# A change to a kernel

A Trainium2 kernel in Tile for eight cores. Each change is traced through the code before it is run; then its result is given, and at the end why.

## The reference

~~~python
import numpy as np
import jax
import jax.numpy as jnp
def _softmax(x, axis=-1):
    return jax.nn.softmax(x, axis=axis)
def _gelu(x):
    return jax.nn.gelu(x, approximate=True)
def _silu(x):
    return jax.nn.silu(x)
def _sigmoid(x):
    return jax.nn.sigmoid(x)
def _layernorm(x, axis=-1, eps=1e-05):
    m = jnp.mean(x, axis=axis, keepdims=True)
    v = jnp.var(x, axis=axis, keepdims=True)
    return (x - m) / jnp.sqrt(v + eps)
def _scatter_add(tgt, idx, src, axis=0):
    return tgt.at[idx].add(src)
def _segment_sum(src, seg, n):
    return jax.ops.segment_sum(src, seg, n)
kernel_name = 'mk_adj_preln_d1_adj_r2_91aaea'
def setup_float32(seed: int=0):
    np.random.seed(seed)
    _w = jnp.asarray
    def _rec_inputs():
        import jax
        import jax.numpy as jnp
        _gk = jax.random.key(0)
        x = 7.22e-05 + 1 * jax.random.normal(jax.random.fold_in(_gk, 1), (32, 256, 128), jnp.float32)
        _w = (1.0 + jnp.arange(256, dtype=jnp.float32)) ** (-0.5)
        _w = _w / _w.mean()
        _pij = jnp.clip(0.0078125 * _w[:, None] * _w[None, :], 0.0, 1.0)
        _a = jax.random.uniform(jax.random.fold_in(_gk, 2), (32, 256, 256)) < _pij
        _a = jnp.logical_or(_a, jnp.swapaxes(_a, -1, -2))
        _a = jnp.logical_or(_a, jnp.eye(256, dtype=bool))
        _af = _a.astype(jnp.float32)
        adj = _af
        return (x, adj)
    x, adj = _rec_inputs()
    def _L0_gnn_setup():
        import jax, jax.numpy as jnp
        import numpy as np
        from jax import lax
        DIM = 128
        EPS = 1e-05
        def _bn(h, g, b, m, v):
            scale = g / jnp.sqrt(v + EPS)
            return h * scale[None, :, None] + (b - m * scale)[None, :, None]
        def _conv1d(h, w, pad):
            return lax.conv_general_dilated(h, w, window_strides=(1,), padding=[(pad, pad)], dimension_numbers=('NCH', 'OIH', 'NCH'))
        key = jax.random.key(0)
        ks = jax.random.split(key, 16)
        bs, n, d = (16, 1024, DIM)
        s = 0.05
        return {'x': jax.random.normal(ks[0], (bs, n, d), jnp.float32), 'mask': jnp.ones((bs, n, n), jnp.float32), 'w_se': jax.random.normal(ks[1], (3, d), jnp.float32) * s, 'b_se': jnp.zeros((3,), jnp.float32), 'conv1_w': jax.random.normal(ks[2], (d, d, 1), jnp.float32) * s, 'bn1_g': jnp.ones((d,), jnp.float32), 'bn1_b': jnp.zeros((d,), jnp.float32), 'bn1_m': jnp.zeros((d,), jnp.float32), 'bn1_v': jnp.ones((d,), jnp.float32), 'conv2_w': jax.random.normal(ks[3], (d, d, 17), jnp.float32) * s, 'bn2_g': jnp.ones((d,), jnp.float32), 'bn2_b': jnp.zeros((d,), jnp.float32), 'bn2_m': jnp.zeros((d,), jnp.float32), 'bn2_v': jnp.ones((d,), jnp.float32), 'w_msg': jax.random.normal(ks[4], (d, d), jnp.float32) * s, 'b_msg': jnp.zeros((d,), jnp.float32), 'w_ih': jax.random.normal(ks[5], (3 * d, 2 * d), jnp.float32) * s, 'b_ih': jnp.zeros((3 * d,), jnp.float32), 'w_hh': jax.random.normal(ks[6], (3 * d, d), jnp.float32) * s, 'b_hh': jnp.zeros((3 * d,), jnp.float32)}
    _L0_gnn_all = _L0_gnn_setup()
    _L0_gnn_in = {k: v for k, v in _L0_gnn_all.items() if k in ('w_se', 'b_se', 'conv1_w', 'bn1_g', 'bn1_b', 'bn1_m', 'bn1_v', 'conv2_w', 'bn2_g', 'bn2_b', 'bn2_m', 'bn2_v', 'w_msg', 'b_msg', 'w_ih', 'b_ih', 'w_hh', 'b_hh')}
    del _L0_gnn_all
    return {'x': x, 'adj': adj, 'L0_gnn_w_se': _L0_gnn_in['w_se'], 'L0_gnn_b_se': _L0_gnn_in['b_se'], 'L0_gnn_conv1_w': _L0_gnn_in['conv1_w'], 'L0_gnn_bn1_g': _L0_gnn_in['bn1_g'], 'L0_gnn_bn1_b': _L0_gnn_in['bn1_b'], 'L0_gnn_bn1_m': _L0_gnn_in['bn1_m'], 'L0_gnn_bn1_v': _L0_gnn_in['bn1_v'], 'L0_gnn_conv2_w': _L0_gnn_in['conv2_w'], 'L0_gnn_bn2_g': _L0_gnn_in['bn2_g'], 'L0_gnn_bn2_b': _L0_gnn_in['bn2_b'], 'L0_gnn_bn2_m': _L0_gnn_in['bn2_m'], 'L0_gnn_bn2_v': _L0_gnn_in['bn2_v'], 'L0_gnn_w_msg': _L0_gnn_in['w_msg'], 'L0_gnn_b_msg': _L0_gnn_in['b_msg'], 'L0_gnn_w_ih': _L0_gnn_in['w_ih'], 'L0_gnn_b_ih': _L0_gnn_in['b_ih'], 'L0_gnn_w_hh': _L0_gnn_in['w_hh'], 'L0_gnn_b_hh': _L0_gnn_in['b_hh']}
def reference_float32(x, adj, L0_gnn_w_se, L0_gnn_b_se, L0_gnn_conv1_w, L0_gnn_bn1_g, L0_gnn_bn1_b, L0_gnn_bn1_m, L0_gnn_bn1_v, L0_gnn_conv2_w, L0_gnn_bn2_g, L0_gnn_bn2_b, L0_gnn_bn2_m, L0_gnn_bn2_v, L0_gnn_w_msg, L0_gnn_b_msg, L0_gnn_w_ih, L0_gnn_b_ih, L0_gnn_w_hh, L0_gnn_b_hh):
    import jax
    import jax.numpy as jnp
    def _L0_gnn_ref(x, mask, w_se, b_se, conv1_w, bn1_g, bn1_b, bn1_m, bn1_v, conv2_w, bn2_g, bn2_b, bn2_m, bn2_v, w_msg, b_msg, w_ih, b_ih, w_hh, b_hh):
        import jax, jax.numpy as jnp
        import numpy as np
        from jax import lax
        DIM = 128
        EPS = 1e-05
        def _bn(h, g, b, m, v):
            scale = g / jnp.sqrt(v + EPS)
            return h * scale[None, :, None] + (b - m * scale)[None, :, None]
        def _conv1d(h, w, pad):
            return lax.conv_general_dilated(h, w, window_strides=(1,), padding=[(pad, pad)], dimension_numbers=('NCH', 'OIH', 'NCH'))
        d = x.shape[-1]
        xc = jnp.transpose(x, (0, 2, 1))
        h = _bn(_conv1d(xc, conv1_w, 0), bn1_g, bn1_b, bn1_m, bn1_v)
        h = jax.nn.relu(h)
        h = _bn(_conv1d(h, conv2_w, 8), bn2_g, bn2_b, bn2_m, bn2_v)
        x_conv = jnp.transpose(jax.nn.relu(h + xc), (0, 2, 1))
        s = x @ w_se.T + b_se
        sq = jnp.sum(s * s, axis=-1)
        dist = sq[:, :, None] + sq[:, None, :] - 2.0 * jnp.einsum('bnd,bmd->bnm', s, s)
        A = jnp.exp(-dist) * mask
        msg = jax.nn.relu(x @ w_msg.T + b_msg)
        x_nmp = jnp.einsum('bnm,bmd->bnd', A, msg)
        x_in = jnp.concatenate([x_conv, x_nmp], axis=-1)
        gi = x_in @ w_ih.T + b_ih
        gh = x @ w_hh.T + b_hh
        gi_r, gi_z, gi_n = (gi[..., :d], gi[..., d:2 * d], gi[..., 2 * d:])
        gh_r, gh_z, gh_n = (gh[..., :d], gh[..., d:2 * d], gh[..., 2 * d:])
        r = jax.nn.sigmoid(gi_r + gh_r)
        z = jax.nn.sigmoid(gi_z + gh_z)
        nn_ = jnp.tanh(gi_n + r * gh_n)
        return (1.0 - z) * nn_ + z * x
    h = jnp.maximum(_layernorm(x, axis=-1), 0.0)
    x = x + _L0_gnn_ref(h, adj, L0_gnn_w_se, L0_gnn_b_se, L0_gnn_conv1_w, L0_gnn_bn1_g, L0_gnn_bn1_b, L0_gnn_bn1_m, L0_gnn_bn1_v, L0_gnn_conv2_w, L0_gnn_bn2_g, L0_gnn_bn2_b, L0_gnn_bn2_m, L0_gnn_bn2_v, L0_gnn_w_msg, L0_gnn_b_msg, L0_gnn_w_ih, L0_gnn_b_ih, L0_gnn_w_hh, L0_gnn_b_hh)
    return x
_drawn_inputs = setup_float32
def setup_float32(seed=0):
    import zlib
    import numpy as np
    out = dict(_drawn_inputs(seed))
    spreads = {'L0_gnn_b_se': (0.0, 0.8),
     'L0_gnn_bn1_g': (1.0, 0.6),
     'L0_gnn_bn1_b': (0.0, 0.344),
     'L0_gnn_bn1_m': (0.0, 0.338),
     'L0_gnn_bn1_v': (1.0, 0.6),
     'L0_gnn_bn2_g': (1.0, 0.6),
     'L0_gnn_bn2_b': (0.0, 0.531),
     'L0_gnn_bn2_m': (0.0, 0.512),
     'L0_gnn_bn2_v': (1.0, 0.6),
     'L0_gnn_b_msg': (0.0, 0.1),
     'L0_gnn_b_ih': (0.0, 0.1),
     'L0_gnn_b_hh': (0.0, 0.341)}
    factors = {}
    for name, (base, spread) in spreads.items():
        noise = np.random.default_rng([zlib.crc32(name.encode()), seed]).standard_normal(out[name].shape)
        drawn = base * np.exp(spread * noise) if base else spread * noise
        out[name] = jnp.asarray(drawn.astype(out[name].dtype))
    for name, factor in factors.items():
        out[name] = (out[name] * factor).astype(out[name].dtype)
    return out
def setup_inputs():
    return {k: jnp.asarray(v).astype(jnp.bfloat16) for k, v in setup_float32(0).items()}
def reference(**inputs):
    out = reference_float32(**{k: v.astype(jnp.float32) for k, v in inputs.items()})
    return jax.tree.map(lambda v: v.astype(jnp.bfloat16), out)
~~~

## The kernel

This version passes the check below. Lines that stand in the diff are not repeated here, as marked.

~~~python
# ... lines 1 to 5 stand in the diff
N_CORES = 8
BF = mybir.dt.bfloat16
F32 = mybir.dt.float32
ACT = mybir.ActivationFunctionType
ALU = mybir.AluOpType
EPS = 1e-5
# ... lines 12 to 17 stand in the diff
def kernel(tc, ins, outs):
# ... lines 19 to 24 stand in the diff
        if t is None:
            return ap[:].rearrange("(p o) -> p o", o=1)
# ... lines 27 to 301 stand in the diff
                    def phys(r):
# ... lines 303 to 330 stand in the diff
~~~

## The check

Each version is built for the chip and then run in the instruction-level simulator with its race detector on. The run must end, and the outputs must be finite and agree with the reference within bounds. A version can fail by a data race, a semaphore race, a deadlock, NaN or inf, wrong values, a read of memory that it has not written, or a refusal by the build. The simulator fills memory that was never written with NaN and refuses most reads of bytes that still belong to an earlier tile. Tile gives a tile its slot at its first write; tiles of one tag take their slots in the order in which the code first writes them, while other ready work may be reordered; a deadlock over slots is found when the kernel is built.

## Change 1, to the kernel above

~~~diff
--- before.py
+++ after.py
@@ -1,5 +1,3 @@
-import concourse.bass as bass
-import concourse.tile as tile
 from concourse import mybir
 from concourse.libnrt import logical_to_physical_core_id, PhysicalAddress
 from concourse.replica_groups import get_dma_mask_from_physical
@@ -12,6 +10,7 @@
 NG = 4
 PADW = 272
 TAPS = 17
+ZW = 32
 W8 = ("core_a", "core_b", "hbm")
 def input_shard_spec():
     return {"x": (W8, None, None), "adj": (W8, None, None)}
@@ -19,6 +18,7 @@
     nc = tc.nc
     out = outs[0]
     x, adj = ins["x"], ins["adj"]
+    PE, A, V, G, S = nc.tensor, nc.scalar, nc.vector, nc.gpsimd, nc.sync
     def inp(name):
         return ins["L0_gnn_" + name]
     def col(ap, t=None):
@@ -27,275 +27,336 @@
         return ap[:].rearrange("(t p) -> p t", p=128)
     with (
         tc.sbuf_pool(name="const", bufs=1) as const,
-        tc.sbuf_pool(name="work", bufs=2) as work,
-        tc.psum_pool(name="trp", bufs=3) as trp,
-        tc.psum_pool(name="mmp", bufs=5) as mmp,
+        tc.psum_pool(name="psum", bufs=8) as psum,
+        tc.manual_schedule(),
     ):
-        ident = const.tile([128, 128], BF, name="ident")
-        hident = const.tile([128, 128], BF, name="hident")
-        ones = const.tile([1, 128], BF, name="ones")
-        x_nat = const.tile([128, NG, 2, 128], BF, name="x_nat")
-        adj_nat = const.tile([128, NG, 2, 256], BF, name="adj_nat")
-        w2n = const.tile([128, 128, TAPS], BF, name="w2n")
-        w2s = const.tile([128, 128, TAPS], BF, name="w2s")
-        w2t = const.tile([128, TAPS, 128], BF, name="w2t")
-        wsm = const.tile([128, 2, 128], BF, name="wsm")
-        wse = const.tile([3, 128], BF, name="wse")
-        wsmt = const.tile([128, 3, 128], BF, name="wsmt")
-        wih = const.tile([128, 3, 256], BF, name="wih")
-        whh = const.tile([128, 3, 128], BF, name="whh")
-        wiht = const.tile([128, 6, 128], BF, name="wiht")
-        whht = const.tile([128, 3, 128], BF, name="whht")
-        bn = const.tile([128, 4, 2], BF, name="bn")
-        bsd = const.tile([128, 2], F32, name="bsd")
-        bsc = const.tile([128, 2], F32, name="bsc")
-        bsh = const.tile([128, 2], F32, name="bsh")
-        bih = const.tile([128, 3], BF, name="bih")
-        bhh = const.tile([128, 3], BF, name="bhh")
-        brz = const.tile([128, 2], F32, name="brz")
-        bhn = const.tile([128, 1], F32, name="bhn")
-        bnn = const.tile([128, 1], F32, name="bnn")
-        bms = const.tile([1, 131], BF, name="bms")
-        h0 = const.tile([128, NG, PADW], BF, name="h0")
-        h1 = const.tile([128, NG, PADW], BF, name="h1")
-        recv = const.tile([128, N_CORES, NG, 256], BF, name="recv")
+        def sb(shape, name, dt=BF):
+            return const.tile(shape, dt, name=name)
+        def bank(shape, dt=F32):
+            return psum.tile(shape, dt, name="bank", tag="bank")
+        ident = sb([128, 128], "ident")
+        e0 = sb([128, 128], "e0")
+        warm = sb([128, 512], "warm")
+        x_nat = sb([128, NG, 2, 128], "x_nat")
+        adj_nat = sb([128, NG, 2, 256], "adj_nat")
+        w2n = sb([128, 128, TAPS], "w2n")
+        w2s = sb([128, 128, TAPS], "w2s")
+        w2t = sb([128, TAPS, 128], "w2t")
+        wc1 = sb([128, 128], "wc1")
+        wmg = sb([128, 128], "wmg")
+        wse = sb([3, 128], "wse")
+        wc1t = sb([128, 128], "wc1t")
+        wmgt = sb([128, 128], "wmgt")
+        wset = sb([128, 2, 3], "wset")
+        wih = sb([128, 3, 256], "wih")
+        whh = sb([128, 3, 128], "whh")
+        wiht = sb([128, 6, 128], "wiht")
+        whht = sb([128, 3, 128], "whht")
+        bn = [sb([128, 4], "bnp%d" % i) for i in range(2)]
+        rsd = [sb([128, 1], "rsd%d" % i, F32) for i in range(2)]
+        bsc = [sb([128, 1], "bsc%d" % i, F32) for i in range(2)]
+        bsh = [sb([128, 1], "bsh%d" % i, F32) for i in range(2)]
+        bih = sb([128, 3], "bih")
+        bhh = sb([128, 3], "bhh")
+        brz = sb([128, 2], "brz", F32)
+        bhn = sb([128, 1], "bhn", F32)
+        bnn = sb([128, 1], "bnn", F32)
+        bms = sb([128, 131], "bms")
+        junk = sb([1, 8], "junk", F32)
+        eps = sb([128, 1], "eps", F32)
+        h0 = sb([128, NG, PADW], "h0")
+        h1 = sb([128, NG, PADW], "h1")
+        hn = sb([128, NG, 2, 128], "hn")
+        Z = sb([128, 2, (NG + 1) * ZW], "Z")
+        sp = sb([128, 2, NG, 3], "sp", F32)
+        sq = sb([128, 2, NG], "sq", F32)
+        ab = sb([128, 2, 256], "ab")
+        recv = sb([128, N_CORES, NG, 256], "recv")
+        ob = sb([128, NG, 2, 128], "ob")
         def xh(g0):
             return x[g0:g0 + 2].rearrange("g (p c) d -> p g c d", c=2)
         def ah(g0):
             return adj[g0:g0 + 2].rearrange("g (p c) m -> p g c m", c=2)
-        nc.sync.dma_start(x_nat[:, 0:2], xh(0))
-        nc.scalar.dma_start(w2n[:], inp("conv2_w")[:])
-        nc.sync.dma_start(x_nat[:, 2:4], xh(2))
-        nc.sync.dma_start(wsm[:, 0], inp("conv1_w")[:].rearrange("o i k -> o (i k)"))
-        nc.sync.dma_start(wsm[:, 1], inp("w_msg")[:])
-        nc.sync.dma_start(wse[:], inp("w_se")[:])
-        nc.scalar.dma_start(adj_nat[:, 0:2], ah(0))
-        nc.scalar.dma_start(adj_nat[:, 2:4], ah(2))
-        nc.sync.dma_start(wih[:], inp("w_ih")[:].rearrange("(t p) i -> p t i", p=128))
-        nc.sync.dma_start(whh[:], inp("w_hh")[:].rearrange("(t p) i -> p t i", p=128))
-        nc.gpsimd.memset(ident[:], 1.0)
-        nc.gpsimd.affine_select(
+        w2d = inp("conv2_w")
+        S.dma_start(x_nat[:, 0:2], xh(0))
+        A.dma_start(wc1[:], inp("conv1_w")[:].rearrange("o i k -> o (i k)"))
+        S.dma_start(w2n[:, 0:64], w2d[:, 0:64])
+        A.dma_start(bn[1][:, 0:1], col(inp("bn2_v")))
+        S.dma_start(bn[1][:, 1:2], col(inp("bn2_g")))
+        A.dma_start(w2n[:, 64:128], w2d[:, 64:128])
+        S.dma_start(x_nat[:, 2:4], xh(2))
+        S.dma_start(wmg[:], inp("w_msg")[:])
+        S.dma_start(wse[:], inp("w_se")[:])
+        S.dma_start(adj_nat[:, 0:2], ah(0))
+        S.dma_start(adj_nat[:, 2:4], ah(2))
+        S.dma_start(wih[:], inp("w_ih")[:].rearrange("(t p) i -> p t i", p=128))
+        S.dma_start(whh[:], inp("w_hh")[:].rearrange("(t p) i -> p t i", p=128))
+        V.memset(warm[:], 0.0)
+        V.memset(junk[:], 0.0)
+        V.memset(eps[:], EPS)
+        V.memset(ident[:], 1.0)
+        V.memset(e0[:], 0.0)
+        V.memset(e0[0:1, :], 1.0)
+        V.memset(bms[:], 0.0)
+        for t in (h0, h1):
+            V.memset(t[:, :, 0:8], 0.0)
+            V.memset(t[:, :, 264:272], 0.0)
+        V.memset(Z[:], 0.0)
+        zv = Z[:].rearrange("p c (g k) -> p c g k", k=ZW)[:, :, 0:NG]
+        V.memset(zv[:, :, :, 18:20], -1.0)
+        A.activation(junk[:], junk[:], ACT.Sqrt)
+        for k, nm in enumerate("vgmb"):
+            G.dma_start(bn[0][:, k:k + 1], col(inp("bn1_" + nm)))
+        G.affine_select(
             out=ident[:], in_=ident[:], pattern=[[-1, 128]], compare_op=ALU.is_equal,
             fill=0.0, base=0, channel_multiplier=1,
         )
-        for k, nm in enumerate(("v", "g", "m", "b")):
-            for j in (1, 0):
-                nc.gpsimd.dma_start(bn[:, k, j:j + 1], col(inp("bn%d_%s" % (j + 1, nm))))
-        nc.gpsimd.dma_start(bms[:, 0:128], inp("b_msg")[:].rearrange("(o d) -> o d", o=1))
-        nc.gpsimd.dma_start(bms[:, 128:131], inp("b_se")[:].rearrange("(o d) -> o d", o=1))
-        nc.gpsimd.dma_start(bih[:], col(inp("b_ih"), 3))
-        nc.gpsimd.dma_start(bhh[:], col(inp("b_hh"), 3))
-        nc.vector.memset(ones[:], 1.0)
-        for t in (h0, h1):
-            nc.vector.memset(t[:, :, 0:8], 0.0)
-            nc.vector.memset(t[:, :, 264:272], 0.0)
-        nc.scalar.mul(hident[:], ident[:], 0.5)
-        def layer_norm(g0):
-            st = work.tile([128, 4, 6], F32, name="st")
-            mv = work.tile([128, 4, 2], F32, name="mv")
-            sd = work.tile([128, 4], F32, name="sd")
-            rs = work.tile([128, 4], F32, name="rs")
-            hn = work.tile([128, 4, 128], BF, name="hn")
-            xs = x_nat[:, g0:g0 + 2].rearrange("p g c d -> p (g c) d")
+        wps = bank([128, 512])
+        for _ in range(15):
+            PE.matmul(wps[:], warm[:, 0:128], warm[:], start=True, stop=True)
+        def ln_stats(hf):
+            st = sb([128, 4, 6], "st%d" % hf, F32)
+            mv = sb([128, 4, 2], "mv%d" % hf, F32)
+            xs = x_nat[:, 2 * hf:2 * hf + 2].rearrange("p g c d -> p (g c) d")
             for k in range(4):
-                nc.vector.bn_stats(st[:, k], xs[:, k])
+                V.bn_stats(st[:, k], xs[:, k])
             for k in range(4):
-                nc.vector.bn_aggr(mv[:, k], st[:, k])
-            nc.vector.tensor_scalar(sd[:], mv[:, :, 1], EPS, None, ALU.add)
-            nc.scalar.activation(sd[:], sd[:], ACT.Sqrt)
-            nc.vector.reciprocal(rs[:], sd[:])
-            for k in range(4):
-                nc.vector.tensor_scalar(
-                    hn[:, k], xs[:, k], mv[:, k, 0:1], rs[:, k:k + 1], ALU.subtract, ALU.mult
-                )
-            ps = trp.tile([128, 8, 128], BF, name="tr")
-            for k in range(4):
-                nc.tensor.transpose(ps[:, k], hn[:, k], ident[:])
-            nc.scalar.activation(
-                h0[:, g0:g0 + 2, 8:264].rearrange("d g (p c) -> d g c p", c=2),
-                ps[:, 0:4].rearrange("d (g c) p -> d g c p", c=2), ACT.Relu,
-            )
-        layer_norm(0)
-        nc.vector.tensor_scalar(bsd[:], bn[:, 0], EPS, None, ALU.add)
-        nc.scalar.activation(bsd[:], bsd[:], ACT.Sqrt)
-        nc.vector.reciprocal(bsc[:], bsd[:])
-        nc.vector.tensor_tensor(bsc[:], bsc[:], bn[:, 1], ALU.mult)
-        nc.vector.tensor_tensor(bsh[:], bsc[:], bn[:, 2], ALU.mult)
-        nc.vector.tensor_tensor(bsh[:], bn[:, 3], bsh[:], ALU.subtract)
-        nc.vector.tensor_scalar(w2s[:], w2n[:], bsc[:, 1:2], None, ALU.mult)
-        ps = trp.tile([128, 8, 128], BF, name="tr")
-        nc.tensor.transpose(ps[:, 0], wsm[:, 0], ident[:])
-        nc.tensor.transpose(ps[:, 1], wsm[:, 1], ident[:])
-        nc.tensor.transpose(ps[:, 2, 0:4][:, 0:3], wse[:], ident[0:3, 0:3])
-        nc.scalar.copy(wsmt[:, 0:2], ps[:, 0:2])
-        nc.scalar.copy(wsmt[:, 2, 0:3], ps[:, 2, 0:3])
-        layer_norm(2)
-        for k0, k1 in ((0, 6), (6, 12), (12, 17)):
-            ps = trp.tile([128, 8, 128], BF, name="tr")
+                V.bn_aggr(mv[:, k], st[:, k])
+            return mv
+        def ln_rstd(hf, mv):
+            rs = sb([128, 4], "rs%d" % hf, F32)
+            sd = sb([128, 4], "sd%d" % hf, F32)
+            A.activation(sd[:], mv[:, :, 1], ACT.Sqrt, bias=eps[:])
+            V.reciprocal(rs[:], sd[:])
+            return rs
+        def ln_norm(hf, mv, rs, k):
+            V.tensor_scalar(hn[:, 2 * hf + k // 2, k % 2], x_nat[:, 2 * hf + k // 2, k % 2],
+                            mv[:, k, 0:1], rs[:, k:k + 1], ALU.subtract, ALU.mult)
+        def bn_rstd(i):
+            sd = sb([128, 1], "bsd%d" % i, F32)
+            A.activation(sd[:], bn[i][:, 0:1], ACT.Sqrt, bias=eps[:])
+            V.reciprocal(rsd[i][:], sd[:])
+        def bn_scale(i):
+            V.tensor_tensor(bsc[i][:], rsd[i][:], bn[i][:, 1:2], ALU.mult)
+        def bn_shift(i):
+            tmp = sb([128, 1], "bnt%d" % i, F32)
+            V.tensor_tensor(tmp[:], bsc[i][:], bn[i][:, 2:3], ALU.mult)
+            V.tensor_tensor(bsh[i][:], bn[i][:, 3:4], tmp[:], ALU.subtract)
+        def h_tr(ps, g):
+            for c in range(2):
+                PE.transpose(ps[:, g % 2, c], hn[:, g, c], ident[:])
+        def h_relu(ps, g):
+            A.activation(h0[:, g, 8:264].rearrange("d (p c) -> d c p", c=2), ps[:, g % 2], ACT.Relu)
+        mv0 = ln_stats(0)
+        bn_rstd(1)
+        rs0 = ln_rstd(0, mv0)
+        G.dma_start(bms[0:1, 128:131], inp("b_se")[:].rearrange("(o d) -> o d", o=1))
+        G.dma_start(bms[0:1, 0:128], inp("b_msg")[:].rearrange("(o d) -> o d", o=1))
+        bn_scale(1)
+        for k in range(4):
+            ln_norm(0, mv0, rs0, k)
+        V.tensor_scalar(w2s[:, 0:64], w2n[:, 0:64], bsc[1][:], None, ALU.mult)
+        V.tensor_scalar(w2s[:, 64:128], w2n[:, 64:128], bsc[1][:], None, ALU.mult)
+        wt = bank([128, 4, 128], BF)
+        PE.transpose(wt[:, 0], wc1[:], ident[:])
+        V.tensor_copy(wc1t[:], wt[:, 0])
+        hps = bank([128, 2, 2, 128], BF)
+        h_tr(hps, 0)
+        h_relu(hps, 0)
+        h_tr(hps, 1)
+        h_relu(hps, 1)
+        bn_rstd(0)
+        for k, nm in ((2, "m"), (3, "b")):
+            G.dma_start(bn[1][:, k:k + 1], col(inp("bn2_" + nm)))
+        bn_scale(0)
+        bn_shift(0)
+        def conv1(hf):
+            ps = bank([128, 2, 256])
+            PE.matmul(ps[:], wc1t[:], h0[:, 2 * hf:2 * hf + 2, 8:264], start=True, stop=True)
+            A.activation(h1[:, 2 * hf:2 * hf + 2, 8:264], ps[:], ACT.Relu, bias=bsh[0][:], scale=bsc[0][:])
+        def w2_tr(k0, k1):
+            ps = bank([128, 8, 128], BF)
             for k in range(k0, k1):
-                nc.tensor.transpose(ps[:, k - k0], w2s[:, :, k], ident[:])
-            nc.any.tensor_copy(w2t[:, k0:k1], ps[:, 0:k1 - k0])
-        def conv1(g0):
-            ps = mmp.tile([128, 2, 256], F32, name="mm")
-            nc.tensor.matmul(ps[:], wsmt[:, 0], h0[:, g0:g0 + 2, 8:264], start=True, stop=True)
-            nc.scalar.activation(
-                h1[:, g0:g0 + 2, 8:264], ps[:], ACT.Relu, bias=bsh[:, 0:1], scale=bsc[:, 0:1]
-            )
+                PE.transpose(ps[:, k - k0], w2s[:, :, k], ident[:])
+            return ps[:, 0:k1 - k0]
+        pa = w2_tr(0, 6)
+        V.tensor_copy(w2t[:, 0:6], pa)
+        conv1(0)
+        pb = w2_tr(6, 12)
+        V.tensor_copy(w2t[:, 6:12], pb)
+        pc = w2_tr(12, 17)
+        A.copy(w2t[:, 12:17], pc)
+        mv1 = ln_stats(1)
+        rs1 = ln_rstd(1, mv1)
+        A.activation(junk[:], junk[:], ACT.Tanh)
+        G.dma_start(bih[:], col(inp("b_ih"), 3))
+        G.dma_start(bhh[:], col(inp("b_hh"), 3))
+        for k in range(4):
+            ln_norm(1, mv1, rs1, k)
+        PE.transpose(wt[:, 1], wmg[:], ident[:])
+        PE.transpose(wt[:, 2, 0:4][:, 0:3], wse[:], ident[0:3, 0:3])
+        A.copy(wmgt[:], wt[:, 1])
+        for j in range(2):
+            A.copy(wset[:, j], wt[:, 2, 0:3])
+        def mask_tr(hf):
+            mk = bank([128, 2, 2, 2, 128], BF)
+            for g in range(2):
+                a = adj_nat[:, 2 * hf + g].rearrange("p c (q k) -> p c k q", k=2)
+                for mc in range(2):
+                    for c in range(2):
+                        PE.transpose(mk[:, g, mc, c], a[:, c, mc], ident[:])
+            return mk
         def chunk(t, g, c, pad=8):
             return t[:, g, pad:pad + 256].rearrange("d (p c) -> d c p", c=2)[:, c]
-        sAB = [None, None]
-        msg = [None, None]
-        xn = [None, None]
-        xc = [None, None]
-        def structure(hf):
-            g0 = 2 * hf
-            ps = mmp.tile([128, 512], F32, name="mm")
-            sps = ps[:, 0:12].rearrange("p (c g r) -> p c g r", c=2, g=2)
-            for c in range(2):
-                for g in range(2):
-                    nc.tensor.matmul(sps[:, c, g], chunk(h0, g0 + g, c), wsmt[:, 2, 0:3],
-                                     start=True, stop=False)
-                    nc.tensor.matmul(sps[:, c, g], ones[:], bms[:, 128:131],
-                                     start=False, stop=True)
-            s = work.tile([128, 2, 2, 3], F32, name="s")
-            nc.scalar.copy(s[:], sps)
-            A = work.tile([128, 2, 2, 32], BF, name="A")
-            B = work.tile([128, 2, 2, 32], BF, name="B")
-            p = work.tile([128, 2, 2, 3], F32, name="p")
-            q = work.tile([128, 2, 2], F32, name="q")
-            e = nc.gpsimd
-            e.memset(A[:], 0.0)
-            e.memset(B[:], 0.0)
-            e.memset(A[:, :, :, 12:14], -1.0)
-            e.memset(B[:, :, :, 14:16], 1.0)
-            e.tensor_copy(B[:, :, :, 0:3], s[:])
-            e.tensor_copy(B[:, :, :, 6:9], s[:])
-            e.tensor_tensor(B[:, :, :, 3:6], s[:], B[:, :, :, 0:3], ALU.subtract)
-            e.tensor_copy(B[:, :, :, 9:12], B[:, :, :, 3:6])
-            e.tensor_scalar(A[:, :, :, 0:3], B[:, :, :, 0:3], 2.0, None, ALU.mult)
-            e.tensor_scalar(A[:, :, :, 3:6], B[:, :, :, 0:3], 2.0, None, ALU.mult)
-            e.tensor_scalar(A[:, :, :, 6:9], B[:, :, :, 3:6], 2.0, None, ALU.mult)
-            e.tensor_scalar(A[:, :, :, 9:12], B[:, :, :, 3:6], 2.0, None, ALU.mult)
-            e.tensor_tensor(p[:], s[:], s[:], ALU.mult)
-            e.tensor_tensor(q[:], p[:, :, :, 0], p[:, :, :, 1], ALU.add)
-            e.tensor_tensor(q[:], q[:], p[:, :, :, 2], ALU.add)
-            e.tensor_copy(B[:, :, :, 12], q[:])
-            e.tensor_tensor(B[:, :, :, 13], q[:], B[:, :, :, 12], ALU.subtract)
-            e.tensor_scalar(A[:, :, :, 14:16], B[:, :, :, 12:14], -1.0, None, ALU.mult)
-            pt = trp.tile([128, 8, 128], BF, name="tr")
-            for c in range(2):
-                nc.tensor.transpose(pt[0:64, c], A[:, c].rearrange("p g r -> p (g r)"), ident[:])
-                nc.tensor.transpose(pt[0:64, 2 + c], B[:, c].rearrange("p g r -> p (g r)"), ident[:])
-            ab = work.tile([64, 2, 256], BF, name="ab")
-            nc.scalar.copy(ab[:].rearrange("k t n -> k (t n)"),
-                           pt[0:64, 0:4].rearrange("k t n -> k (t n)"))
-            sAB[hf] = ab
-        def messages(hf):
-            g0 = 2 * hf
-            ps = mmp.tile([128, 2, 2, 128], F32, name="mm")
-            m = work.tile([128, 2, 2, 128], BF, name="msg")
+        def conv2_mm(ps, gs, taps):
+            for k in taps:
+                if k < 0:
+                    PE.matmul(ps, ident[:], h0[:, gs, 8:264], start=True, stop=False)
+                else:
+                    PE.matmul(ps, w2t[:, k], h1[:, gs, k:k + 256], start=False, stop=k == TAPS - 1)
+        mk = [None, None]
+        msg = [sb([128, 2, 2, 128], "msg%d" % i) for i in range(2)]
+        def msg_mm(hf):
+            ps = bank([128, 2, 2, 128])
             for g in range(2):
                 for c in range(2):
-                    nc.tensor.matmul(ps[:, g, c], chunk(h0, g0 + g, c), wsmt[:, 1],
-                                     start=True, stop=False)
-                    nc.tensor.matmul(ps[:, g, c], ones[:], bms[:, 0:128], start=False, stop=True)
-            nc.scalar.activation(m[:], ps[:], ACT.Relu)
-            msg[hf] = m
-        def attend(hf):
-            g0 = 2 * hf
-            mk = trp.tile([128, 2, 2, 2, 128], BF, name="tr")
-            for g in range(2):
-                a = adj_nat[:, g0 + g].rearrange("p c (q k) -> p c k q", k=2)
-                for mc in range(2):
-                    for c in range(2):
-                        nc.tensor.transpose(mk[:, g, mc, c], a[:, c, mc], ident[:])
-            ab = sAB[hf]
-            am = work.tile([128, 2, 2, 256], BF, name="am")
-            nps = mmp.tile([128, 2, 256], F32, name="mm")
-            dps = [mmp.tile([128, 2, 256], F32, name="mm") for _ in range(2)]
+                    PE.matmul(ps[:, g, c], chunk(h0, 2 * hf + g, c), wmgt[:], start=g + c == 0, stop=False)
+            PE.matmul(ps[:].rearrange("p g c d -> p (g c) d"), e0[:],
+                      bms[:, 0:128].unsqueeze(1).to_broadcast([128, 4, 128]), start=False, stop=True)
+            A.activation(msg[hf][:], ps[:], ACT.Relu)
+        c2a = bank([128, 2, 256])
+        conv2_mm(c2a[:], slice(0, 2), range(-1, 7))
+        mk[0] = mask_tr(0)
+        hps = bank([128, 2, 2, 128], BF)
+        h_tr(hps, 2)
+        h_relu(hps, 2)
+        h_tr(hps, 3)
+        h_relu(hps, 3)
+        conv2_mm(c2a[:], slice(0, 2), range(7, 14))
+        conv1(1)
+        sps = bank([128, 2, NG, 2, 3])
+        for c in range(2):
+            for g in range(NG):
+                PE.matmul(sps[:, c, g], chunk(h0, g, c), wset[:], start=g + c == 0, stop=False)
+        PE.matmul(sps[:].rearrange("p c g s r -> p (c g s) r"), e0[:],
+                  bms[:, 128:131].unsqueeze(1).to_broadcast([128, 16, 3]), start=False, stop=True)
+        conv2_mm(c2a[:], slice(0, 2), range(14, 17))
+        s6 = sps[:].rearrange("p c g s r -> p c g (s r)")
+        V.tensor_copy(zv[:, :, :, 3:9], s6)
+        A.activation(sp[:], s6[:, :, :, 0:3], ACT.Square, scale=0.5 ** 0.5)
+        V.tensor_tensor(zv[:, :, :, 0:3], s6[:, :, :, 0:3], zv[:, :, :, 3:6], ALU.subtract)
+        V.tensor_reduce(sq[:], sp[:], mybir.AxisListType.X, ALU.add)
+        V.tensor_tensor(zv[:, :, :, 9:12], s6[:, :, :, 0:3], zv[:, :, :, 3:6], ALU.subtract)
+        V.tensor_copy(zv[:, :, :, 15], sq[:])
+        V.tensor_copy(zv[:, :, :, 21], sq[:])
+        V.tensor_tensor(zv[:, :, :, 16], sq[:], zv[:, :, :, 15], ALU.subtract)
+        V.tensor_tensor(zv[:, :, :, 22], sq[:], zv[:, :, :, 15], ALU.subtract)
+        bn_shift(1)
+        xc = sb([128, NG, 256], "xc")
+        A.activation(xc[:, 0:2], c2a[:], ACT.Relu, bias=bsh[1][:])
+        msg_mm(0)
+        mk[1] = mask_tr(1)
+        zp = bank([128, 2, 2, 128], BF)
+        for w in range(2):
+            for c in range(2):
+                PE.transpose(zp[:, w, c], Z[:, c, 3 * w:3 * w + 128], ident[:])
+        V.tensor_copy(ab[:], zp[:].rearrange("k w c p -> k w (c p)"))
+        msg_mm(1)
+        G.tensor_scalar(whh[:, 2], whh[:, 2], 0.5, None, ALU.mult)
+        G.tensor_tensor(brz[:], bih[:, 0:2], bhh[:, 0:2], ALU.add)
+        G.tensor_scalar(brz[:], brz[:], 0.5, None, ALU.mult)
+        G.tensor_scalar(bhn[:], bhh[:, 2:3], 0.5, None, ALU.mult)
+        G.tensor_tensor(bnn[:], bih[:, 2:3], bhn[:], ALU.add)
+        ps = bank([128, 8, 128], BF)
+        for t in range(3):
+            for b in range(2):
+                PE.transpose(ps[:, 2 * t + b], wih[:, t, b * 128:b * 128 + 128], ident[:])
+        V.tensor_copy(wiht[:], ps[:, 0:6])
+        ps = bank([128, 8, 128], BF)
+        for t in range(3):
+            PE.transpose(ps[:, t], whh[:, t], ident[:])
+        V.tensor_copy(whht[:], ps[:, 0:3])
+        ex = sb([128, NG, 2, 256], "ex")
+        am = sb([128, NG, 2, 256], "am")
+        xn = sb([128, NG, 256], "xn")
+        def dist(g):
+            ps = bank([128, 2, 256])
+            r = slice(32 * g, 32 * g + 32)
             for mc in range(2):
-                for g in range(2):
-                    r = slice(32 * g, 32 * g + 32)
-                    nc.tensor.matmul(dps[g][:, mc], ab[r, 0, mc * 128:mc * 128 + 128], ab[r, 1],
-                                     start=True, stop=True)
-            for g in range(2):
-                ex = work.tile([128, 2, 256], BF, name="ex")
-                nc.scalar.activation(ex[:], dps[g][:], ACT.Exp)
-                nc.vector.tensor_tensor(
-                    am[:, g], ex[:], mk[:, g].rearrange("m a c p -> m a (c p)"), ALU.mult)
+                PE.matmul(ps[:, mc], ab[r, 0, mc * 128:mc * 128 + 128], ab[r, 1],
+                          start=True, stop=True)
+            A.activation(ex[:, g], ps[:], ACT.Exp, scale=2.0)
+            V.tensor_tensor(am[:, g], ex[:, g], mk[g // 2][:, g % 2].rearrange("m a c p -> m a (c p)"), ALU.mult)
+        def nmp(hf):
+            ps = bank([128, 2, 256])
             for g in range(2):
                 for mc in range(2):
-                    nc.tensor.matmul(nps[:, g], msg[hf][:, g, mc], am[:, g, mc],
-                                     start=mc == 0, stop=mc == 1)
-            xn[hf] = work.tile([128, 2, 256], BF, name="xn")
-            nc.vector.tensor_copy(xn[hf][:].rearrange("d g (p c) -> d g c p", c=2),
-                                  nps[:].rearrange("d g (c p) -> d g c p", c=2))
-        def conv2(hf):
-            g0 = 2 * hf
-            ps = mmp.tile([128, 2, 256], F32, name="mm")
-            nc.tensor.matmul(ps[:], ident[:], h0[:, g0:g0 + 2, 8:264], start=True, stop=False)
-            for k in range(TAPS):
-                nc.tensor.matmul(ps[:], w2t[:, k], h1[:, g0:g0 + 2, k:k + 256],
-                                 start=False, stop=k == TAPS - 1)
-            xc[hf] = work.tile([128, 2, 256], BF, name="xc")
-            nc.scalar.activation(xc[hf][:], ps[:], ACT.Relu, bias=bsh[:, 1:2])
-        ob = [const.tile([128, 2, 256], BF, name="ob%d" % i) for i in range(2)]
-        def gru(hf):
-            g0 = 2 * hf
-            hh = h0[:, g0:g0 + 2, 8:264]
-            def gate(t):
-                ps = mmp.tile([128, 2, 256], F32, name="mm")
-                nc.tensor.matmul(ps[:], whht[:, t], hh, start=True, stop=False)
-                nc.tensor.matmul(ps[:], wiht[:, 2 * t + 1], xn[hf][:], start=False, stop=False)
-                nc.tensor.matmul(ps[:], wiht[:, 2 * t], xc[hf][:], start=False, stop=t < 2)
-                return ps
-            p2 = mmp.tile([128, 2, 256], F32, name="mm")
-            nc.tensor.matmul(p2[:], whht[:, 2], hh, start=True, stop=True)
-            rp = gate(0)
-            tr = work.tile([128, 2, 256], BF, name="tr_")
-            nc.scalar.activation(tr[:], rp[:], ACT.Tanh, bias=brz[:, 0:1], scale=0.5)
-            zp = gate(1)
-            np_ = gate(2)
-            q = work.tile([128, 2, 256], BF, name="q_")
-            nc.vector.scalar_tensor_tensor(q[:], p2[:], bhn[:], tr[:], ALU.add, ALU.mult)
-            nc.tensor.matmul(np_[:], ident[:], q[:], start=False, stop=True)
-            tz = work.tile([128, 2, 256], BF, name="tz")
-            nc.scalar.activation(tz[:], zp[:], ACT.Tanh, bias=brz[:, 1:2], scale=0.5)
-            nn = work.tile([128, 2, 256], BF, name="nn")
-            nc.scalar.activation(nn[:], np_[:], ACT.Tanh, bias=bnn[:])
-            d = work.tile([128, 2, 256], BF, name="d_")
-            nc.vector.tensor_tensor(d[:], hh, nn[:], ALU.subtract)
-            e = work.tile([128, 2, 256], BF, name="e_")
-            nc.vector.scalar_tensor_tensor(e[:], tz[:], 1.0, d[:], ALU.add, ALU.mult)
-            po = mmp.tile([128, 2, 2, 128], F32, name="mm")
-            for g in range(2):
+                    PE.matmul(ps[:, g], msg[hf][:, g, mc], am[:, 2 * hf + g, mc],
+                              start=mc == 0, stop=mc == 1)
+            V.tensor_copy(xn[:, 2 * hf:2 * hf + 2].rearrange("d g (p c) -> d g c p", c=2),
+                          ps[:].rearrange("d g (c p) -> d g c p", c=2))
+        def gru_pre(gs):
+            n = gs.stop - gs.start
+            hh = h0[:, gs, 8:264]
+            p = [bank([128, n, 256]) for _ in range(4)]
+            PE.matmul(p[3][:], whht[:, 2], hh, start=True, stop=True)
+            for t in range(2):
+                PE.matmul(p[t][:], whht[:, t], hh, start=True, stop=False)
+                PE.matmul(p[t][:], wiht[:, 2 * t + 1], xn[:, gs], start=False, stop=False)
+            PE.matmul(p[2][:], wiht[:, 5], xn[:, gs], start=True, stop=False)
+            return p
+        def gru_main(gs, p, nm):
+            n = gs.stop - gs.start
+            hh = h0[:, gs, 8:264]
+            rp, zp, np_, p2 = p
+            def t_(name):
+                return sb([128, n, 256], name + nm)
+            PE.matmul(rp[:], wiht[:, 0], xc[:, gs], start=False, stop=True)
+            tr = t_("tr")
+            A.activation(tr[:], rp[:], ACT.Tanh, bias=brz[:, 0:1], scale=0.5)
+            PE.matmul(np_[:], wiht[:, 4], xc[:, gs], start=False, stop=False)
+            PE.matmul(zp[:], wiht[:, 2], xc[:, gs], start=False, stop=True)
+            q = t_("q")
+            V.scalar_tensor_tensor(q[:], p2[:], bhn[:], tr[:], ALU.add, ALU.mult)
+            tz = t_("tz")
+            A.activation(tz[:], zp[:], ACT.Tanh, bias=brz[:, 1:2], scale=0.5)
+            return rp, tz, np_, q
+        def gru_mid(gs, np_, q, nm):
+            n = gs.stop - gs.start
+            PE.matmul(np_[:], ident[:], q[:], start=False, stop=True)
+            nn = sb([128, n, 256], "nn" + nm)
+            A.activation(nn[:], np_[:], ACT.Tanh, bias=bnn[:])
+            return nn
+        def gru_post(gs, tz, nn, nm):
+            n = gs.stop - gs.start
+            hh = h0[:, gs, 8:264]
+            zc = sb([128, n, 256], "zc" + nm)
+            V.tensor_scalar(zc[:], tz[:], 0.5, 0.5, ALU.mult, ALU.add)
+            d = sb([128, n, 256], "d" + nm)
+            V.tensor_tensor(d[:], hh, nn[:], ALU.subtract)
+            e = sb([128, n, 256], "e" + nm)
+            V.tensor_tensor(e[:], zc[:], d[:], ALU.mult)
+            f = sb([128, n, 256], "f" + nm)
+            V.tensor_tensor(f[:], nn[:], e[:], ALU.add)
+            return f
+        def gru_out(gs, f):
+            n = gs.stop - gs.start
+            po = bank([128, n, 2, 128], BF)
+            for g in range(n):
                 for c in range(2):
-                    nc.tensor.matmul(po[:, g, c], chunk(nn, g, c, 0), ident[:], start=True, stop=False)
-                    nc.tensor.matmul(po[:, g, c], chunk(e, g, c, 0), hident[:], start=False, stop=True)
-            nc.vector.tensor_tensor(ob[hf][:].rearrange("p g (c d) -> p g c d", c=2), po[:],
-                                    x_nat[:, g0:g0 + 2], ALU.add)
-        conv1(0)
-        structure(0)
-        conv1(2)
-        structure(1)
-        messages(0)
-        messages(1)
-        nc.gpsimd.tensor_scalar(whh[:, 2], whh[:, 2], 0.5, None, ALU.mult)
-        ps = trp.tile([128, 8, 128], BF, name="tr")
-        for t in range(3):
-            for b in range(2):
-                nc.tensor.transpose(ps[:, 2 * t + b], wih[:, t, b * 128:b * 128 + 128], ident[:])
-        nc.any.tensor_copy(wiht[:], ps[:, 0:6])
-        ps = trp.tile([128, 8, 128], BF, name="tr")
-        for t in range(3):
-            nc.tensor.transpose(ps[:, t], whh[:, t], ident[:])
-        nc.any.tensor_copy(whht[:], ps[:, 0:3])
-        nc.gpsimd.tensor_tensor(brz[:], bih[:, 0:2], bhh[:, 0:2], ALU.add)
-        nc.gpsimd.tensor_scalar(brz[:], brz[:], 0.5, None, ALU.mult)
-        nc.gpsimd.tensor_scalar(bhn[:], bhh[:, 2:3], 0.5, None, ALU.mult)
-        nc.gpsimd.tensor_tensor(bnn[:], bih[:, 2:3], bhn[:], ALU.add)
-        with tc.collective(replica_groups=[list(range(N_CORES))], shared_outs=[recv[:]], sems=2) as cc:
-            def exchange(hf):
+                    PE.transpose(po[:, g, c], chunk(f, g, c, 0), ident[:])
+            V.tensor_tensor(ob[:, gs], po[:], x_nat[:, gs], ALU.add)
+        P0, P2, P3 = slice(0, 2), slice(2, 3), slice(3, 4)
+        for g in range(2):
+            dist(g)
+        c2b = bank([128, 1, 256])
+        conv2_mm(c2b[:], P2, range(-1, 9))
+        nmp(0)
+        conv2_mm(c2b[:], P2, range(9, 17))
+        A.activation(xc[:, P2], c2b[:], ACT.Relu, bias=bsh[1][:])
+        with tc.collective(replica_groups=[list(range(N_CORES))], shared_outs=[recv[:]], sems=3) as cc:
+            def exchange(i, gs):
+                n = gs.stop - gs.start
                 for arm in tc.SwitchCoreId([mybir.EngineType.Pool, mybir.EngineType.SP]):
                     rank = arm.logical % N_CORES
                     base = arm.logical - rank
@@ -303,28 +364,47 @@
                         return logical_to_physical_core_id(base + r, arm.node_id_4)
                     def mask(r):
                         return get_dma_mask_from_physical(phys(r), phys(0))
-                    gs = slice(2 * hf, 2 * hf + 2)
+                    rv = recv[:].rearrange("p r g k -> p g r k")
                     if rank:
                         to = PhysicalAddress.from_phys(phys(0), node_id=arm.node_id_4)
                         assert to.rid == arm.pa.rid
                         cc.remote_dma(
-                            recv[:, rank, gs], ob[hf][:], remote_sem=cc.sems[hf],
+                            recv[:, rank, gs], ob[:, gs].rearrange("p g c d -> p g (c d)"),
+                            remote_sem=cc.sems[i],
                             pid=to.pnc, routing_id=to.rid, dma_engine_mask=mask(rank),
                         )
                     else:
                         total = sum(bin(mask(r)).count("1") for r in range(1, N_CORES))
                         o = out[:].rearrange("(r g) (p c) d -> g p r (c d)", g=NG, c=2)
-                        for g in range(2):
-                            nc.sync.dma_start(o[2 * hf + g][:, 0], ob[hf][:, g])
+                        for g in range(gs.start, gs.stop):
+                            nc.sync.dma_start(o[g][:, 0], ob[:, g].rearrange("p c d -> p (c d)"))
                         cc.wait_entry_barrier(synchronizes=[recv[:, :, gs]])
-                        cc.wait_inc(cc.sems[hf], total, acquire=[recv[:, :, gs]])
-                        for g in range(2):
-                            nc.sync.dma_start(o[2 * hf + g][:, 1:], recv[:, 1:, 2 * hf + g])
-            conv2(0)
-            attend(0)
-            conv2(1)
-            gru(0)
-            exchange(0)
-            attend(1)
-            gru(1)
-            exchange(1)
+                        cc.wait_inc(cc.sems[i], total, acquire=[recv[:, :, gs]])
+                        for g in range(gs.start, gs.stop):
+                            nc.sync.dma_start(o[g][:, 1:], recv[:, 1:, g])
+            p = gru_pre(P0)
+            _, tz, np_, q = gru_main(P0, p, "a")
+            for g in range(2, 4):
+                dist(g)
+            nn = gru_mid(P0, np_, q, "a")
+            f = gru_post(P0, tz, nn, "a")
+            c2c = bank([128, 1, 256])
+            conv2_mm(c2c[:], P3, range(-1, 8))
+            gru_out(P0, f)
+            nmp(1)
+            exchange(0, P0)
+            p = gru_pre(P2)
+            _, tz, np_, q = gru_main(P2, p, "b")
+            conv2_mm(c2c[:], P3, range(8, 14))
+            nn = gru_mid(P2, np_, q, "b")
+            f = gru_post(P2, tz, nn, "b")
+            conv2_mm(c2c[:], P3, range(14, 17))
+            A.activation(xc[:, P3], c2c[:], ACT.Relu, bias=bsh[1][:])
+            gru_out(P2, f)
+            exchange(1, P2)
+            p = gru_pre(P3)
+            _, tz, np_, q = gru_main(P3, p, "c")
+            nn = gru_mid(P3, np_, q, "c")
+            f = gru_post(P3, tz, nn, "c")
+            gru_out(P3, f)
+            exchange(2, P3)
~~~

### Trace

1. The diff, hunk by hunk.
 - Imports: `bass` and `tile` are dropped. `ZW = 32` is added, with engine aliases `PE, A, V, G, S`.
 - Pools: `work`, `trp` and `mmp` go. One PSUM pool, tag `bank`, `bufs=8`, takes their place, plus `tc.manual_schedule()`. All SBUF tiles come from `const`.
 - Loads, memsets, warm-up matmuls into `wps`, layer norm and batch norm with `bias=eps[:]`.
 - conv1, `w2_tr`, masks, messages with `e0`/`bms` bias matmuls, and the distance operands in `Z`.
 - Attention: `dist` per graph, `nmp` per pair of graphs. The GRU is split into `gru_pre`, `gru_main`, `gru_mid`, `gru_post`, `gru_out`.
 - Exchange: three pieces (P0, P2, P3), `sems=3`, regions of `recv`.

2. Banks: does any moment need more than eight? Early tiles are `wps, wt, hps, pa, conv1, pb, pc, c2a`, exactly eight. `mk[0]` comes next, and `wps` is already finished with no reader. `wt` ends at `A.copy(wset[:, j], wt[:, 2, 0:3])`, which stands before `c2a`. `mk[0]` stays live through `dist(1)` and `mk[1]` through `dist(3)`. While both live, the others are short: `zp`, `msg`, two transposes, two `dist`, `c2b`, one `nmp`. At `gru_pre(P0)` there are four banks plus `mk[1]`; two `dist` tiles make seven. Then `c2c`, `po` and `nmp` follow as the gate banks are read out. At `gru_pre(P2)` there are four plus `c2c`. Every release needed stands earlier in the code than the write that wants the slot, so with slots taken from a free pool no cycle forms.

3. Bank sizes: `mk` is 2*2*2*128*2 = 2048 bytes. `w2_tr` is 8*128*2 = 2048. `msg` is 4*128*4 = 2048. Each fits one bank. SBUF is dominated by `recv` at 16384 bytes and three 4352-byte weight tiles, far below the limit. The `sb` names (`tra`, `qb`, `zcc`, `ab`, `e0` and so on) do not repeat.

4. Accumulation flags: does `start=g + c == 0` on `sps` lose anything? The first matmul clears the bits of the bank over all four quadrants. The other seven find clear bits and overwrite, each on its own six columns. The bias matmul then adds on set bits. The Trainium skill's PSUM page names this idiom as valid when columns are disjoint. `msg_mm` is the same with 128-column pieces. In `dist` and `nmp` a second `start=True` clears bits only after the first group in that bank has ended, and the data stay.

5. `e0` as stationary: row 0 is one, the rest zero, so output = `bms[0, n]` on all partitions. `bms` is fully zeroed before the two row-0 DMAs, so no unwritten row is multiplied.

6. `Z` for graph 0. Columns 0:3 = lo, 3:9 = hi twice, 9:12 = lo, 15/16 = the two halves of sq, 18:20 = -1, 21/22 = sq halves, others zero. Window 0 pairs column r with column r+3.
 - r 0..2: lo*hi. r 3..5: hi*hi. r 6..8: hi*lo. r 9..11: lo times columns 12..14, zero.
 - r 15, 16: sq(n) times -1. r 18, 19: -1 times sq(m). r 21, 22: sq times columns 24, 25, zero.
 - r 29..31 of window 1 reach the next graph's columns 0..2, but window 0 there is zero; for graph 3, columns 128..130 are zeroed by `V.memset(Z[:], 0.0)`.
 `sp` is squared with scale sqrt(0.5), so sq is half the norm; the sum is -dist/2, and `scale=2.0` in Exp restores -dist. lo*lo is negligible. This closes.

7. PSUM sharing of `sps` by ScalarE and VectorE, and of `hps` by PE and ScalarE: these are within one tile, and Tile serializes same-bank pairs of two engines. Each VectorE instruction has at most one PSUM input (`s6` with `zv`; `ex` with `mk`; `po` with `x_nat`). GpSimd touches only SBUF.

8. Layouts: node n = 2p+c. `h_relu` writes `(p c) -> c p`. `mk` holds adj[2p+c, 2q+mc] at [q, mc, c, p], matching `ps[:, mc]` with columns (c p). `xn` is written back through `d g c p`. These agree.

9. Norm scales: `bn[i]` columns are v, g, m, b; `bn_shift` gives b - scale*m. conv2 weights are scaled by `bsc[1]` on the output-channel partition before transposing, and `ident` adds `h0`. Correct.

10. GRU gates r and z. `gru_pre` issues `whht[:, t]` on `hh` with start, then `wiht[:, 2t+1]` on `xn`, for t = 0, 1. `gru_main` adds `wiht[:, 0]` and `wiht[:, 2]` on `xc`. Tanh at scale 0.5 with halved biases gives 2*sigmoid-1. Output: `zc = 0.5*tz+0.5`, `f = nn + zc*(h-nn)`, equal to the reference.

11. GRU candidate gate: are all terms present? The reference needs gi_n + r*gh_n with r = 0.5 + 0.5*tr, that is gi_n + 0.5*gh_n + 0.5*gh_n*tr. `whh[:, 2]` is halved by GpSimd before transposing, so `whht[:, 2]` on `hh` is 0.5*W*h. Writes to `np_ = p[2]`:
 - `PE.matmul(p[2][:], wiht[:, 5], xn[:, gs], start=True, stop=False)`
 - `PE.matmul(np_[:], wiht[:, 4], xc[:, gs], start=False, stop=False)`
 - `PE.matmul(np_[:], ident[:], q[:], start=False, stop=True)`
 `q` is `(p2 + bhn) * tr`, which is 0.5*gh_n*tr. The bias `bnn` is bih_n + 0.5*bhh_n. The weight part of 0.5*gh_n, 0.5*W*h, should be a fourth matmul. Removed `gate(2)` issued it through `nc.tensor.matmul(ps[:], whht[:, t], hh, start=True, stop=False)`. The new loop is `for t in range(2)`, and `whht[:, 2]` goes only into `p[3]`, read only for `q`.

12. Could the term be recovered elsewhere? `tr` is a plain Tanh output, with no +1; `scalar_tensor_tensor` adds only `bhn`. `gru_mid` adds only `q` and `bnn`. No line restores it, in any of P0, P2, P3.

13. Size: W has spread 0.05 over 128 inputs with h of RMS about 0.7, so W*h is about 0.4 and the missing half about 0.2. Through tanh and (1-z) near one half, the output is off by roughly 0.05 to 0.1 across the whole tensor, against outputs near 1. That is far above bf16 rounding.

14. Exchange: three sems, each rank's mask bits unchanged in number. Only rank 0 waits for the arrivals, on its own `recv` regions; the other ranks send. `ob[:, gs]` regions do not overlap. `rv` is unused. No hang or race is visible.

15. Weighing: the new bias idiom, the bank rotation and the exchange hold by the printed lines. The missing `whht[:, 2]` matmul into `np_` is certain on every schedule and stays finite. The forecast is wrong values, provided the build accepts the unseen behaviour of `manual_schedule`.

Verdict before the run: it gives wrong values (chance of passing: 5 in 100).

### Result

The version gave wrong values.

~~~text
AssertionError: relative error 5.141995e-02 > 2e-2
assert 0.0514199513580821 < 0.02
~~~

## Trying a fix

Step 11 found this fault. The relative error 5.141995e-02 against the bound 2e-2 is the finite miss that the absent `whht[:, 2]` product in `p[2]` predicts. The repair opens that group with `whht[:, 2]` on `hh`, before the `wiht[:, 5]` matmul, for all three slices.

~~~diff
--- before.py
+++ after.py
@@ -304,5 +304,6 @@
                 PE.matmul(p[t][:], whht[:, t], hh, start=True, stop=False)
                 PE.matmul(p[t][:], wiht[:, 2 * t + 1], xn[:, gs], start=False, stop=False)
-            PE.matmul(p[2][:], wiht[:, 5], xn[:, gs], start=True, stop=False)
+            PE.matmul(p[2][:], whht[:, 2], hh, start=True, stop=False)
+            PE.matmul(p[2][:], wiht[:, 5], xn[:, gs], start=False, stop=False)
             return p
         def gru_main(gs, p, nm):
~~~

The candidate gate regains 0.5*W*h; with `q` and `bnn` it equals gi_n + r*gh_n. `start=True` moves to the new first matmul, so the group still clears its bank once. No tile or bank is added, and `whht` and `hh` are already read by the same function. A second numerical fault hidden under the first is the remaining risk; the recount of the distance operands and layouts shows none. Chance of passing: 95 in 100.

The patched version passed the check.

The pass confirms that the one absent product made the values wrong; the bound of 2e-2 is met with banks, `Z`, the bias matmuls and the exchange as the change wrote them. It does not prove those parts beyond the simulator, and the patched version was not run on a chip. The patch cures the fault and gives up no part of the change: `gru_pre` serves all three slices, so no other place needs mending.

## Why change 1 failed

The rule is the reference's own `gi_n + r * gh_n`: with r = 0.5 + 0.5*tr, and `q` holding only 0.5*gh_n*tr, the other half of gh_n must reach the candidate's Tanh too: its bias part comes through `bnn`, and its weight part has to be added as well, in this kernel by a matmul into `np_`. Before the change, `gate(t)` issued `whht[:, t]` on `hh` for t = 2 too, which supplied the weight part. The code fixes the arithmetic, so a chip running the failing version would also compute the wrong sum (not run).

The trace in hindsight. The forecast was right. Step 11 decided it by listing every write to `np_` and missing `whht[:, 2]`; step 12 closed the other ways back.

Step 2 holds at "there are four banks plus `mk[1]`; two `dist` tiles make seven": `c2b` is allocated and read before `gru_pre(P0)`, so the seven stands. Its conclusion is conditional, "with slots taken from a free pool"; the patched version writes its banks in the same order and was built without a deadlock.

Step 13's "roughly 0.05 to 0.1 across the whole tensor" was an estimate; the message gives a relative error, which is not the same measure but is of that size. The patched version leaves banks, `Z`, the bias idiom and the exchange unchanged, so the check accepts those in the simulator.

To carry over. When a gate helper is split into a loop over some gates and a hand-written remainder, list every matmul into each accumulator and compare the terms with the reference, above all where a halved weight serves twice.
